# A change to a kernel

A Trainium2 kernel in raw Bass. Each change is traced through the code before it is run; then its result is given, and at the end why.

## The inputs

From the reference program:

~~~python
kernel_name = 'mk_sandwich_d1_jaxref_r8_9dc564'
~~~

The reference program's inputs, by name, type and shape:

~~~text
L0_attn_x: float32 [8, 256, 128]
L0_attn_W_qkv: float32 [128, 384]
L0_attn_b_qkv: float32 [384]
L0_attn_W_out: float32 [128, 128]
L0_attn_b_out: float32 [128]
L0_attn_rel_bias: float32 [257, 16]
L0_ffn_w1_w: float32 [512, 128]
L0_ffn_w1_s: float32 [512]
L0_ffn_w2_w: float32 [512, 128]
L0_ffn_w2_s: float32 [512]
L0_ffn_h1_w: float32 [512, 512]
L0_ffn_h1_s: float32 [512]
L0_ffn_h2_w: float32 [512, 512]
L0_ffn_h2_s: float32 [512]
L0_ffn_w3_w: float32 [128, 512]
L0_ffn_w3_s: float32 [128]
~~~

## The kernel

This version passes the check below. Parts that the changes do not touch are left out, as marked.

~~~python
import concourse.bass as bass
from concourse import mybir
from contextlib import ExitStack
F32 = mybir.dt.float32
F32R = mybir.dt.float32r
I32 = mybir.dt.int32
AX = mybir.AxisListType
ALU = mybir.AluOpType
ACT = mybir.ActivationFunctionType
B, S, D = 8, 256, 128
H, DK = 16, 8
HID = 512
P = 128
EPS = 1e-5
TOK = B * S
NT = TOK // P
TPB = S // P
# ... lines 18 to 21 left out
CH = 512
NCH = TOK // CH
TPC = CH // P
BPC = CH // S
NK = HID // P
PAIRS = H // 2
GROUPS = H // 4
HALF = H // 2
PARTS = 4
KROWS = PARTS * DK
VC = DK + 1
PRING = 4
RANGES = 2
RPAIRS = PAIRS // RANGES
W1, W2, W_H1, W_H2, W3 = 0, HID, 2 * HID, 2 * HID + NK * HID, 2 * HID + 2 * NK * HID
WCOLS = W3 + NK * D
# ... lines 38 to 41 left out
UNITS = ((0, 2), (2, 2), (4, 4), (8, 4), (12, 4))
# ... lines 43 to 49 left out
def windows(ap, start, step, count, width):
    return bass.AP(tensor=ap.tensor, offset=ap.offset + start, ap=[list(ap.ap[0]), [step, count], [1, width]])
def pair_windows(ap, s):
    return bass.AP(tensor=ap.tensor, offset=ap.offset + 2 * s * WIN,
                   ap=[list(ap.ap[0]), [WIN, 2], [P, 2], [1, S]])
def reverse(ap):
    n = ap.shape[-1]
    return bass.AP(tensor=ap.tensor, offset=ap.offset + n - 1, ap=[list(ap.ap[0]), [-1, n]])
# ... lines 58 to 64 stand in the diff
        def sb(name, shape, dt=F32):
            return ctx.enter_context(nc.sbuf_tensor(name, shape, dt))
        def sem(name):
            return ctx.enter_context(nc.semaphore(name))
        ident = sb("ident", [P, P])
        identr = sb("identr", [P, P], F32R)
        wq_sb = sb("wq_sb", [P, D])
        wk_sb = sb("wk_sb", [P, D])
# ... lines 73 to 78 stand in the diff
        stats = sb("stats", [P, TPC, 6])
        mv = sb("mv", [P, NT, 2])
        rstd = sb("rstd", [P, NT])
        mhalf = sb("mhalf", [P, TPC])
        table_loaded = sb("table_loaded", [P, 1])
        xn = sb("xn", [P, TPC, D])
        xT = sb("xT", [P, CH])
        z_parts = sb("z_parts", [P, 2, TOK], F32R)
        w_hi = sb("w_hi", [P, WCOLS], F32R)
        w_lo = sb("w_lo", [P, WCOLS])
        qk_parts = [view[:, 2 * CH * n:2 * CH * (n + 2)].rearrange("p (a i n) -> p a i n", a=2, i=2)
                    for view in (z_parts[:, :, :].rearrange("p a n -> p (a n)"), w_hi) for n in (0, 2)]
        def unit_of_parts(a, u):
            first, tiles = UNITS[u]
            at = first % TPC * P
# ... lines 94 to 99 stand in the diff
        room = sb("room", [P, max(rows_at + 4 * PAIRS * S, 2 * NK * CH * SLOTS)], F32R)
        table_hi = room[:, hi_at:lo_at].rearrange("p (h c) -> p h c", h=H)
        table_lo = room[:, lo_at:rows_at].rearrange("p (h c) -> p h c", h=2 * len(BY_PE))
        q_rows = room[:, rows_at:rows_at + 2 * PAIRS * S].rearrange("p (a h n) -> p a h n", a=2, h=PAIRS)
        k_rows = room[:, rows_at + 2 * PAIRS * S:rows_at + 4 * PAIRS * S].rearrange(
            "p (a h n) -> p a h n", a=2, h=PAIRS)
        ffn_parts = room[:, 0:2 * NK * CH * SLOTS].rearrange("p (q a k n) -> p q a k n", a=2, q=SLOTS, k=NK)
        vx = sb("vx", [P, NT, H, VC])
        mx = sb("mx", [P, RANGES, TPB, 2, RPAIRS])
        mrow = sb("mrow", [2 * RPAIRS, RANGES, S], F32R)
        zeros = sb("zeros", [2 * PAIRS, S], F32R)
        ones = sb("ones", [2 * PAIRS, S], F32R)
        blank = sb("blank", [P, P], F32R)
        ring = sb("ring", [P, PRING * 4 * S])
        probs = ring[:, :].rearrange("p (a k j n) -> p a k j n", a=PRING, k=2, j=2)
        xT_of = (ring[:, 0:S], ring[:, S:2 * S], ring[:, 4 * S:4 * S + CH], xT[:, :], xT[:, :])
# ... lines 116 to 125 left out
        w3s_sb = sb("w3s_sb", [P, 1])
        act_f = ring[:, 0:2 * NK * CH].rearrange("p (a k n) -> p a k n", a=2, k=NK)
        gate = raw[:, :, :].rearrange("p h c -> p (h c)")[:, 0:2 * CH].rearrange("p (a n) -> p a n", a=2)
        y3T = y_and_z[:, 0:CH]
        w_low_all_0 = xn[:, :, :].rearrange("p t d -> p (t d)")
        x_norm = (xn[:, 0:2, :], xn[:, 2:4, :], y_and_z[:, :].rearrange("p (t d) -> p t d", t=TPC), xn, xn)
        place = [ctx.enter_context(nc.psum_tensor(f"place{i}", [P, 2, 2 * S], F32)) for i in range(3)]
        pv = ctx.enter_context(nc.psum_tensor("pv", [P, 512], F32))
# ... lines 134 to 140 stand in the diff
        Y3_BANK, BACK_BANK = (5, 0), (1, 2)
        def max_tile(i):
            return place[1 + i % 2 if i < PAIRS else i % 3]
# ... lines 144 to 151 stand in the diff
        ident_loaded = sem("ident_loaded")
        qk_w_in = sem("qk_w_in")
        wv_in = sem("wv_in")
        bv_in = sem("bv_in")
        out_w_in = sem("out_w_in")
        raw_in = [sem(f"raw_in{s}") for s in range(PAIRS)]
# ... lines 158 to 160 left out
        blank_set = sem("blank_set")
        bq_scaled = sem("bq_scaled")
# ... lines 163 to 169 stand in the diff
        var_set = sem("var_set")
        rstd_set = sem("rstd_set")
        xn_set = sem("xn_set")
        xnT_ready = sem("xnT_ready")
        xT_set = sem("xT_set")
        q_ready = sem("q_ready")
        k_ready = sem("k_ready")
        v_ready = sem("v_ready")
        qk_hi_set = sem("qk_hi_set")
# ... lines 179 to 185 stand in the diff
        ms_ready = sem("ms_ready")
        ms_read = sem("ms_read")
        mT_ready = sem("mT_ready")
        mrow_set = sem("mrow_set")
# ... lines 190 to 241 left out
            return ffn_parts[:, slot, 0, k, :], ffn_parts[:, slot, 1, k, :]
        LAST = NCH - 1
# ... lines 244 to 254 stand in the diff
        WPIECES = WCOLS // WPIECE
        SPLIT_AT = ((), (0,), (1,), (2, 3), (4, 5, 6, 7), (8, 9, 10), (), ())
        def wait_gate_low(eng, c, k):
            eng.wait_ge((g_lo_pool, g_lo_dve)[k % 2], c * (NK // 2) + k // 2 + 1)
# ... lines 259 to 264 left out
        def wait_max_place(eng, i):
            if 2 <= i < PAIRS:
                eng.wait_ge(ms_read, i - 1)
            elif i == PAIRS:
                eng.wait_ge(ms_read, PAIRS)
            elif i > PAIRS:
# ... lines 271 to 289 stand in the diff
                                  ap=[[1, P], [EXT, 2], [1, WIN]])).then_inc(raw_in[s], 16)
        def send_mrow(eng, b, r):
            eng.wait_ge(mrow_set, b * RANGES + r + 1)
            for half in range(2):
                to = 64 * half + KROWS
                eng.dma_start(q_rows[to:to + 1, b % 2, r * RPAIRS:(r + 1) * RPAIRS, :].bitcast(F32),
                              mrow[half * RPAIRS:(half + 1) * RPAIRS, r, :].bitcast(F32)).then_inc(mrow_in[r], 16)
        @block.sync
        def _(sp):
            xv = x.rearrange("(t p) d -> p t d", p=P)
            def load_x(u):
                first, tiles = UNITS[u]
                sp.dma_start(xs[:, first:first + tiles, :], xv[:, first:first + tiles, :]).then_inc(x_in[u], 16)
            load_x(0)
            sp.dma_start(ident[:, :], ident_in).then_inc(ident_loaded, 16)
            load_x(1)
# ... lines 306 to 318 stand in the diff
                sp.dma_start(bass.AP(tensor=dram.tensor, offset=dram.offset + first * plane,
# ... lines 320 to 342 stand in the diff
                    for rows, dram, second in ((q_rows, q_dram, 0), (k_rows, k_dram, 1)):
                        for n in range(2):
                            to = 64 * half + n * 2 * DK
                            src = bass.AP(tensor=dram.tensor,
                                          offset=n * second * P * TOK + (half * HALF + first) * TOK + b * S,
                                          ap=[[H * TOK, 2 * DK], [TOK, pairs], [1, S]])
                            sp.dma_start(rows[to:to + 2 * DK, b % 2, first:first + pairs, :].bitcast(F32),
                                         src).then_inc(done, 16)
            def load_rows(b, r):
                if b % BPC == 0 and r == 0:
                    sp.wait_ge(parts_out[UNIT_OF[b]], PARTS_OUT)
                for half in range(2):
                    to = 64 * half + KROWS
# ... lines 356 to 373 stand in the diff
            matrices = ((W1, w1), (W2, w2), (W_H1, h1), (W_H2, h2), (W3, w3))
            for b in range(B):
                if b > 0:
                    send_mrow(sp, b, 1)
                if b == 1:
                    for dst, src in ((hs[:, 0, :], s1), (hs[:, 1, :], s2), (hs[:, 2, :], h1s), (hs[:, 3, :], h2s),
                                     (w3s_sb[:, :], w3s)):
                        sp.dma_start(dst, src).then_inc(scales_in, 16)
                if 1 <= b <= len(matrices):
                    at, src = matrices[b - 1]
                    sp.dma_start(w_lo[:, at:at + src.shape[-1]], src).then_inc(ffn_w_in[b - 1], 16)
                if b + 2 < B:
                    sp.wait_ge(st_ready, b * PAIRS + RPAIRS)
                    load_rows(b + 2, 0)
                if b == 0:
                    for dst, src in ((wo_sb[:, :], wo), (bo_bc[:, :], bo.broadcast_to((P, D)))):
                        sp.dma_start(dst, src).then_inc(out_w_in, 16)
# ... lines 391 to 395 left out
                if b + 2 < B:
                    sp.wait_ge(st_ready, b * PAIRS + PAIRS)
                    load_rows(b + 2, 1)
            ov = out.rearrange("(t p) d -> p t d", p=P)
            for c in range(NCH + 1):
                first, tiles = (c * TPC, TPC) if c < LAST else (LAST * TPC + (c - LAST) * TPB, TPB)
                sp.wait_ge(out_set, c + 1)
                sp.dma_start(ov[:, first:first + tiles, :], xs[:, first:first + tiles, :]).then_inc(out_done, 16)
            sp.wait_ge(out_done, (NCH + 1) * 16)
        @block.gpsimd
        def _(pool):
# ... lines 407 to 412 stand in the diff
                pool.wait_ge(var_set, n)
                nc.gpsimd.tensor_tensor(rstd[:, at:at + width], mv[:, at:at + width, 1], mhalf[:, 0:width],
                                        ALU.pow).then_inc(rstd_set, 1)
            def x_inv_std(u):
                inv_std(u + 1, UNITS[u][1], UNITS[u][0])
            def table_high(s):
                pool.wait_ge(raw_in[s], 16)
                nc.gpsimd.tensor_copy(table_hi[:, 2 * s:2 * s + 2, :],
                                      raw[:, 2 * s:2 * s + 2, :]).then_inc(table_hi_pool, 1)
# ... lines 422 to 432 stand in the diff
            x_inv_std(4)
            def split_weights(piece):
                pool.wait_ge(ffn_w_in[matrix_of(piece)], 16)
                if piece * WPIECE < 4 * CH:
                    pool.wait_ge(parts_out[3], PARTS_OUT)
                elif piece * WPIECE < 8 * CH:
                    pool.wait_ge(parts_out[4], PARTS_OUT)
# ... lines 440 to 445 left out
                nc.gpsimd.tensor_copy(w_hi[:, cols], w_lo[:, cols]).then_inc(w_hi_set, 1)
# ... lines 447 to 452 left out
                if last:
                    pool.wait_ge(v_ready, NU)
                is_0 = xT[:, :] if last else w_hi[:, WCOLS - WPIECE:WCOLS]
                nc.gpsimd.tensor_scalar(is_0, w_lo[:, cols], 0.0, None, ALU.is_equal).then_inc(w_low_is_0_set, 1)
                pool.wait_ge(w_low_is_0_set, piece + 1)
                nc.gpsimd.tensor_tensor(w_low_all_0, w_low_all_0, is_0 if last else is_0.bitcast(F32),
                                        ALU.mult).then_inc(w_low_all_0_set, 1)
# ... lines 460 to 484 left out
        def _(dve):
            nc.vector.memset(blank[:, :].bitcast(F32), 0.0).then_inc(blank_set, 1)
# ... lines 487 to 500 left out
            def x_moments(u):
                first, tiles = UNITS[u]
                dve.wait_ge(x_in[u], 16)
                moments(lambda t: xs[:, first + t, :], tiles, u * 2, first)
            def x_normalize(u):
                first, tiles = UNITS[u]
                dve.wait_ge(rstd_set, u + 1)
                if u >= 3:
                    dve.wait_ge(xnT_ready, 2 if u == 3 else 4)
                for t in range(tiles):
# ... lines 511 to 517 stand in the diff
                    in0=reverse_rows(src) if i == 0 else src, scalar=bq_sb[:, i:i + 1],
                    in1=qk_hi[u][:, i, :].bitcast(F32).rearrange("p (b n) -> p b n", n=S),
                    op0=ALU.add, op1=ALU.subtract).then_inc(qk_lo_set, 1)
            def keep_v(u):
                first, tiles = UNITS[u]
                dve.wait_ge(v_ready, u + 1)
                if u == 0:
                    dve.wait_ge(const_set, 2)
# ... lines 526 to 556 stand in the diff
                    mx[:, s // RPAIRS, :, :, s % RPAIRS].rearrange("p i k -> p k i"),
                    max_tile(b * PAIRS + s)[:, :, :].rearrange("p k (i n) -> p k i n", i=TPB),
                    AX.X, ALU.max, negate=True).then_inc(ms_read, 1)
            def write_bias(i):
                wait_score_place(dve, i)
                nc.vector.tensor_copy(score_tile(i)[:, :, :].rearrange("p k (j n) -> p k j n", j=2),
                                      pair_windows(raw[:, :, :], i % PAIRS)).then_inc(bias_set_dve, 1)
            base = POST_MOMENTS
            def weigh(b, it):
# ... lines 566 to 568 left out
                nc.vector.reciprocal(rsum[:, :], heads[:, :, DK]).then_inc(dve_order, 1)
                dve.wait_ge(dve_order, n)
                nc.vector.tensor_tensor(
                    on[:, it, :].rearrange("p (h d) -> p h d", h=H), heads[:, :, 0:DK],
                    rsum[:, :].rearrange("p (h o) -> p h o", o=1).broadcast_to((P, H, DK)),
                    ALU.mult).then_inc(on_set, 1)
# ... lines 575 to 600 left out
            def z_low(b):
                dve.wait_ge(z_hi_set, b + 1)
                tok = slice(b * S, (b + 1) * S)
                nc.vector.tensor_tensor(z_parts[:, 1, tok], misc[:, 0:S], z_parts[:, 0, tok].bitcast(F32),
# ... lines 605 to 610 stand in the diff
                dve.wait_ge(w_low_top_set, 1)
                nc.vector.tensor_scalar(w_low_top[:, :], w_low_top[:, :], 0.0, None,
# ... lines 613 to 616 left out
            for b in range(B):
                for s in range(PAIRS):
# ... lines 619 to 622 left out
                    if s + 2 in by_dve(b):
                        if b == 0:
                            dve.wait_ge(raw_in[s + 2], 16)
# ... lines 626 to 663 left out
            def gate_product(c, k):
# ... lines 665 to 669 left out
                nc.vector.scalar_tensor_tensor(
                    out=act_f[:, G_HALF[c], k, :], in0=bank[GBANK[k % 2][1]], scalar=hs[:, 1, k:k + 1],
                    in1=gate[:, k % 2, :], op0=ALU.mult, op1=ALU.mult).then_inc(gate_set, 1)
# ... lines 673 to 729 left out
            def end_norm(half):
                n, at = LAST + half, half * TPB
# ... lines 732 to 739 left out
                nc.vector.tensor_tensor(xc, xc, xn[:, at:at + TPB, :], ALU.add).then_inc(out_set, 1)
# ... lines 741 to 754 left out
                end_norm(half)
        @block.scalar
# ... lines 757 to 762 stand in the diff
            nc.scalar.activation(table_loaded[:, :], mhalf[:, 0:1], ACT.Exp)
            def keep_xT(u):
# ... lines 765 to 804 stand in the diff
                    act.wait_ge(pv_ready, b * GROUPS + ((s - PRING) // 2 + 1))
                nc.scalar.activation(probs[:, s % PRING, :, :, :].rearrange("p k j n -> p (k j n)"),
                                     score_tile(b * PAIRS + s)[:, :, :].rearrange("p k n -> p (k n)"),
                                     ACT.Exp).then_inc(exp_done, 1)
            def write_bias(i):
                wait_score_place(act, i)
                nc.scalar.copy(score_tile(i)[:, :, :].rearrange("p k (j n) -> p k j n", j=2),
                               pair_windows(raw[:, :, :], i % PAIRS)).then_inc(bias_set, 1)
            def keep_weighted(b, g):
                act.wait_ge(pv_ready, b * GROUPS + (g + 1))
                nc.scalar.copy(oT[:, b % 2, g, :], reverse(pv[:, 0:S])).then_inc(oT_set, 1)
            def keep_onT(b):
                act.wait_ge(onT_ready, b + 1)
                nc.scalar.copy(onT[:, :], misc[:, 0:S]).then_inc(onT_set, 1)
# ... lines 819 to 825 stand in the diff
                    ahead = b * PAIRS + s + 1
# ... lines 827 to 846 left out
                    if s == 6:
                        if b == 1:
                            keep_xT(4)
                        if b in (2, 3):
# ... lines 851 to 857 stand in the diff
            nc.scalar.activation(table_loaded[:, :], mhalf[:, 0:1], ACT.Silu)
            act.wait_ge(scales_in, 80)
            def gate_silu(c, k):
# ... lines 861 to 864 left out
                nc.scalar.activation(gate[:, k % 2, :], bank[GBANK[k % 2][0]], ACT.Silu,
                                     scale=hs[:, 0, k:k + 1]).then_inc(silu_done, 1)
            def gate_high(c, k):
                act.wait_ge(gate_set, c * NK + (k + 1))
                nc.scalar.copy(parts_of(G_SLOT[c], k)[0], act_f[:, G_HALF[c], k, :]).then_inc(g_hi_act, 1)
            def layer(c, i, outputs=range(NK)):
                ready, done, hi_set, slot, half, at = (
                    (a1_ready, a1_set, a1_hi_set, A1_SLOT, A1_HALF, A1_BANK),
                    (a2_ready, a2_set, a2_hi_set, A2_SLOT, A2_HALF, A2_BANK))[i]
                for k in outputs:
# ... lines 875 to 882 left out
                    nc.scalar.activation(tile, bank[at[c][k]], ACT.Gelu, scale=hs[:, 2 + i, k:k + 1]).then_inc(done, 1)
                    act.wait_ge(done, c * NK + (k + 1))
                    nc.scalar.copy(parts_of(slot[c], k)[0], tile).then_inc(hi_set, 1)
            def keep_y3T(c):
                act.wait_ge(y3_ready, c + 1)
                nc.scalar.mul(y3T[:, :], bank[7], w3s_sb[:, 0:1]).then_inc(y3T_set, 1)
            def keep_y3(c, first=False):
# ... lines 890 to 892 left out
                nc.scalar.copy(xn[:, :, :].rearrange("p t d -> p (t d)"), bank[7]).then_inc(y3_set, 1)
# ... lines 894 to 937 left out
        def _(pe):
            mm = nc.tensor.matmul
            def stream(o, weights, columns, count):
                for _ in range(count):
                    mm(o[:, 0:2 * P], weights[:, :], windows(columns[:, :], 0, 0, 2, P), start=True, stop=True,
                       skip_group_check=True)
# ... lines 944 to 951 stand in the diff
                mm(bank[(QBANK, KBANK)[i][u]][:, 0:UNITS[u][1] * P], w[:, :], xT_of[u], start=True,
# ... lines 953 to 959 stand in the diff
            stream(bank[3], blank, blank, 28)
# ... lines 961 to 999 stand in the diff
                        mm(max_tile(b * PAIRS + s)[:, half, it * S:(it + 1) * S],
# ... lines 1001 to 1010 stand in the diff
                              start=False, stop=True, skip_group_check=True)
                last.then_inc(ms_ready, 1)
            def maxima_T(b, r):
                pe.wait_ge(ms_read, b * PAIRS + RPAIRS * (r + 1))
                for it in range(TPB):
                    last = nc.tensor.transpose(misc[0:2 * RPAIRS, it * P:(it + 1) * P],
                                               mx[:, r, it, :, :].rearrange("p k s -> p (k s)"), ident[:, :])
                last.then_inc(mT_ready, 1)
            def scores(b, s):
                if s % RPAIRS == 0:
                    pe.wait_ge(mrow_in[s // RPAIRS], (b + 1) * MROW_DMAS * 16)
# ... lines 1022 to 1043 left out
            def weighted(b, g):
                pe.wait_ge(exp_done, b * PAIRS + (2 * g + 2))
                if g == 0:
                    pe.wait_ge(v_set, max(UNIT_OF[b] + 1, 3))
# ... lines 1048 to 1068 left out
            def project(b):
                pe.wait_ge(onT_set, b + 1)
                for it in range(TPB):
                    last = mm(misc[:, it * P:(it + 1) * P], onT[:, it * P:(it + 1) * P], wo_sb[:, :],
                              start=True, stop=True)
                last.then_inc(y_ready, 1)
            def norm_T(b):
                pe.wait_ge(z_set, b + 1)
# ... lines 1077 to 1095 stand in the diff
                    scores(b, s)
                    if more:
                        max_scores(b + 1, s)
                        max_bias(b + 1, s)
                    if s in BY_PE:
                        score_bias(b, s)
                    if s == 0:
                        if b > 0:
                            weighted(b - 1, GROUPS - 1)
# ... lines 1105 to 1111 stand in the diff
                            weighted(b, s // 2 - 1)
                    if b > 0:
                        if s == 1:
                            pe.wait_ge(mrow_set, b * RANGES + 2)
# ... lines 1116 to 1120 left out
                        if s == 4:
# ... lines 1122 to 1124 left out
                            if not more:
                                pe.wait_ge(y_read, b)
                                pe.wait_ge(w_low_top_set, 2)
                                mm(misc[0:1, 0:P], w_low_top[:, :], ident[:, :], start=True,
                                   stop=True).then_inc(w_low_row, 1)
                    if b == 0:
                        if s == 1:
                            pe.wait_ge(mrow_set, 2)
                            x_T(3)
                        if s == 2:
# ... lines 1135 to 1144 stand in the diff
                        if b == 1:
                            x_T(4)
                        if b == 2:
                            pe.wait_ge(xT_set, 5)
                        if b in (2, 3):
                            q_and_k(4, b - 2)
                        if b == 4:
                            v(4)
                    if s == 5 and more:
                        if b == 0:
                            pe.wait_ge(v_set, 4)
                        else:
                            pe.wait_ge(y_read, b)
                        maxima_T(b + 1, 0)
                    if s == 7 and b > 0 and more:
# ... lines 1160 to 1166 stand in the diff
                            pe.wait_ge(mrow_set, b * RANGES + 3)
                        norm_T(b - 1)
            weighted(B - 1, GROUPS - 1)
            def product(o, weight, x, exact, first=True, last=True):
                hi, lo = x
                w = w_hi[:, weight]
                mm(o, w, hi, start=first, stop=False)
# ... lines 1174 to 1180 left out
            def gate(c, k, exact):
# ... lines 1182 to 1187 left out
                product(bank[GBANK[k % 2][1]], columns(W2, 0, k, HID), zc, exact).then_inc(up_ready, 1)
# ... lines 1189 to 1221 left out
            def last_layer3(exact):
                pe.wait_ge(a2_set, 2 * NK + 3)
                def part(half, j):
# ... lines 1225 to 1232 left out
                for half in range(2):
                    part(half, NK - 1).then_inc(last_y3_ready[half], 1)
# ... lines 1235 to 1239 left out
            def last_tokens_back(half):
                pe.wait_ge(a2_set, 2 * NK + 4 + half)
                pe.wait_ge(last_y3T_set[half], 1)
                for t in range(TPB):
                    at = half * S + t * P
# ... lines 1245 to 1306 left out
def kernel(**inputs):
# ... lines 1308 to 1310 left out
    a = {k.removeprefix("L0_"): np.asarray(v) for k, v in inputs.items()}
    w = a["attn_W_qkv"]
    bqkv = a["attn_b_qkv"]
    rel = np.ascontiguousarray(a["attn_rel_bias"].T)[SLOT_HEAD]
    pad = ((0, 0), (P - 1, EXT - REL - (P - 1)))
    col = lambda v: v.reshape(-1, 1)
    by_dim = lambda m: m.reshape(-1, H, DK).transpose(0, 2, 1).reshape(-1, D)
# ... lines 1318 to 1327 stand in the diff
        "h1": weights(a["ffn_h1_w"]), "h1s": tiles(a["ffn_h1_s"]),
        "h2": weights(a["ffn_h2_w"]), "h2s": tiles(a["ffn_h2_s"]),
        "w3": weights(a["ffn_w3_w"]), "w3s": col(a["ffn_w3_s"]),
        "ident_in": np.eye(P, dtype=np.float32),
    }
    arrays = {k: np.ascontiguousarray(v) for k, v in arrays.items()}
# ... lines 1334 to 1339 left out
~~~

## The check

Each version is built for the chip and then run in the instruction-level simulator with its race detector on. The run must end, and the outputs must be finite and agree with the reference within bounds. A version can fail by a data race, a semaphore race, a deadlock, NaN or inf, wrong values, a read of memory that it has not written, or a refusal by the build. The simulator fills memory that was never written with NaN and refuses most reads of bytes that still belong to an earlier tile. The race detector takes semaphore waits and drains, with what follows from them, as order. Queue order serves between TensorE's matmuls and transposes, except in the row-tile case below; on another engine it does not order a compute instruction's write after an earlier compute instruction's read, whatever the distance. It also counts as data races, when nothing orders them, two engines on one PSUM bank and 32-partition quadrant, reads included; two matmuls from different row tiles of one tiling mode into one bank and quadrant; and two Pool instructions in which different Q7 cores both read or both write the same 16 partitions, the cores being counted from each operand's start partition. A wait on an engine's compute instruction covers its earlier compute instructions. Most reads of SBUF or PSUM bytes last written under another tensor's name are refused, padding included.

## Change 1, to the kernel above

~~~diff
--- before.py
+++ after.py
@@ -58,7 +58,7 @@
 def reverse_rows(ap):
     (row, m), (_, n) = ap.ap[1], ap.ap[2]
     return bass.AP(tensor=ap.tensor, offset=ap.offset + n - 1, ap=[list(ap.ap[0]), [row, m], [-1, n]])
-def build(nc, x, wq, wk, wv, bqk, bv, wo, bo, ext, w1, s1, w2, s2, h1, h1s, h2, h2s, w3, w3s,
+def build(nc, x, wq, wk, wv, bqk, brows, bv, wo, bo, ext, w1, s1, w2, s2, h1, h1s, h2, h2s, w3, w3s,
           ident_in, out):
     ctx = ExitStack()
     with ctx:
@@ -73,6 +73,9 @@
         wv_sb = sb("wv_sb", [P, D])
         wo_sb = sb("wo_sb", [P, D])
         bq_sb = sb("bq_sb", [P, 2])
+        brows_sb = sb("brows_sb", [P, 2, PAIRS + 1])
+        low_bias = sb("low_bias", [P, 2, PAIRS])
+        minus_ident = sb("minus_ident", [P, P], F32R)
         bv_bc = sb("bv_bc", [P, D])
         bo_bc = sb("bo_bc", [P, D])
         xs = sb("xs", [P, NT, D])
@@ -94,6 +97,8 @@
             return qk_parts[first // TPC][:, a, :, at:at + tiles * P]
         qk_hi = [unit_of_parts(0, u) for u in range(NU)]
         qk_lo = [unit_of_parts(1, u) for u in range(NU)]
+        row_w = w_lo[:, 0:2 * PAIRS * P].rearrange("p (a s n) -> p a s n", a=2, s=PAIRS)
+        taken = [qk_parts[0][:, n, :, 0:S] for n in range(2)]
         raw = sb("raw", [P, H, WIN])
         hi_at, lo_at = 0, H * WIN
         rows_at = lo_at + 2 * len(BY_PE) * WIN
@@ -134,7 +139,8 @@
         misc = ctx.enter_context(nc.psum_tensor("misc", [P, 512], F32))
         bank = [place[0][:, 0, :], place[0][:, 1, :], place[1][:, 0, :], place[1][:, 1, :],
                 place[2][:, 0, :], place[2][:, 1, :], pv[:, :], misc[:, :]]
-        TBANK, QBANK, KBANK, VBANK = (0, 4, 0, 7, 7), (1, 6, 1, 7, 7), (2, 7, 0, 7, 7), (3, 5, 6, 7, 7)
+        TBANK, QBANK, KBANK, VBANK = (7, 7, 6, 7, 7), (None, 5, 6, 7, 7), (None, 4, 7, 7, 7), (6, 6, 6, 7, 7)
+        T_AT, V_AT = (0, S, 0, 0, 0), (0, S, 0, 0, 0)
         GBANK = ((0, 1), (2, 3))
         A1_BANK = ((4, 5, 6, 0), (1, 2, 3, 4), (6, 4, 5, 0), (1, 2, 3, 6))
         A2_BANK = ((5, 6, 0, 1), (2, 3, 4, 5), (4, 5, 0, 1), (2, 3, 6, 4))
@@ -144,8 +150,6 @@
         def score_tile(i):
             return place[i % 3]
         SHARED = PAIRS - 2
-        q_first = nc.dram_tensor("q_first", (PARTS, P, S), F32, kind="Internal").ap()
-        k_first = nc.dram_tensor("k_first", (PARTS, P, S), F32, kind="Internal").ap()
         q_dram = nc.dram_tensor("q_parts", (2, P, TOK), F32, kind="Internal").ap()
         k_dram = nc.dram_tensor("k_parts", (3, P, TOK), F32, kind="Internal").ap()
         x_in = [sem(f"x_in{u}") for u in range(NU)]
@@ -163,7 +167,16 @@
         identr_set = sem("identr_set")
         ones_set = sem("ones_set")
         extra_in = sem("extra_in")
-        table_hi_set = sem("table_hi_set")
+        brows_in = sem("brows_in")
+        brows_scaled = sem("brows_scaled")
+        low_bias_set = sem("low_bias_set")
+        minus_set = sem("minus_set")
+        row_zeros = sem("row_zeros")
+        row_w_set = [sem(f"row_w_set{i}") for i in range(2)]
+        row_ready = sem("row_ready")
+        taken_set = sem("taken_set")
+        row_less = sem("row_less")
+        rows_set = sem("rows_set")
         table_hi_pool = sem("table_hi_pool")
         table_lo_set = sem("table_lo_set")
         dve_order = sem("dve_order")
@@ -179,7 +192,6 @@
         qk_lo_set = sem("qk_lo_set")
         v_set = sem("v_set")
         parts_out = [sem(f"parts_out{u}") for u in range(NU)]
-        first_rows_in = [sem(f"first_rows_in{r}") for r in range(RANGES)]
         second_rows_in = sem("second_rows_in")
         rows_in = [[sem(f"rows_in{r}{p}") for p in range(2)] for r in range(RANGES)]
         mrow_in = [sem(f"mrow_in{r}") for r in range(RANGES)]
@@ -244,11 +256,9 @@
         ZERO_DMAS = 2
         MROW_DMAS = 2
         PARTS_OUT = 4 * 16
-        FIRST_DMAS = 4
         SECOND_DMAS = 8
         ROW_DMAS = 8
         POST_MOMENTS = 2 * NU
-        TABLE_BY_ACT = 6
         scale = float(1.0 / DK ** 0.5)
         def matrix_of(piece):
             return sum(piece * WPIECE >= at for at in (W2, W_H1, W_H2, W3))
@@ -271,19 +281,13 @@
                 eng.wait_ge(exp_done, i - PAIRS)
         def wait_score_place(eng, i):
             if i == 0:
-                eng.wait_ge(qk_lo_set, 6)
+                eng.wait_ge(rows_set, 2 * PAIRS)
             elif i == 1:
                 eng.wait_ge(ms_read, PAIRS - 1)
             elif i + SHARED < B * PAIRS:
                 eng.wait_ge(ms_read, i + SHARED + 1)
             else:
                 eng.wait_ge(exp_done, i - 2)
-        def first_rows(eng, rows, dram, r):
-            for half in range(2):
-                src = bass.AP(tensor=dram.tensor, offset=(half * HALF + r * RPAIRS) * S,
-                              ap=[[H * S, KROWS], [S, RPAIRS], [1, S]])
-                eng.dma_start(rows[64 * half:64 * half + KROWS, 0, r * RPAIRS:(r + 1) * RPAIRS, :].bitcast(F32),
-                              src).then_inc(first_rows_in[r], 16)
         def load_table(eng, s):
             eng.dma_start(raw[:, 2 * s:2 * s + 2, :],
                           bass.AP(tensor=ext.tensor, offset=2 * s * EXT,
@@ -306,13 +310,16 @@
             load_table(sp, 0)
             load_x(2)
             load_table(sp, 1)
+            load_table(sp, 2)
             sp.wait_ge(ones_set, 2)
             for half in range(2):
                 to = 64 * half + KROWS
                 for rows, src in ((q_rows, zeros), (k_rows, ones)):
-                    sp.dma_start(rows[to:to + 1, :, :, :].bitcast(F32), src[:, :].bitcast(F32)).then_inc(extra_in, 16)
+                    sp.dma_start(rows[to:to + 1, 1, :, :].bitcast(F32), src[0:PAIRS, :].bitcast(F32)).then_inc(extra_in, 16)
+            load_table(sp, 3)
+            load_table(sp, 4)
             load_x(3)
-            load_table(sp, 2)
+            load_table(sp, 5)
             def store_twice(dram, first, step, src, done):
                 plane, row = dram.ap[0][0], dram.ap[1][0]
                 at = src.ap[0][0]
@@ -320,23 +327,17 @@
                                      ap=[[row, P], [step * plane, 2], [1, src.shape[-1]]]),
                              bass.AP(tensor=src.tensor, offset=src.offset,
                                      ap=[[at, P], [0, 2], [1, src.shape[-1]]])).then_inc(done, 16)
-            def store_first():
-                for i, (dram, hi_step) in enumerate(((q_first, 2), (k_first, 3))):
-                    sp.wait_ge(qk_hi_set, i + 1)
-                    store_twice(dram, 0, hi_step, qk_hi[0][:, i, :].bitcast(F32), parts_out[0])
-                    sp.wait_ge(qk_lo_set, i + 1)
-                    store_twice(dram, 1, 4 - hi_step if i else 2, qk_lo[0][:, i, :].bitcast(F32), parts_out[0])
             def store_parts(u):
                 first, tiles = UNITS[u]
                 tok = slice(first * P, (first + tiles) * P)
                 for i, dram in enumerate((q_dram, k_dram)):
-                    sp.wait_ge(qk_hi_set, u * 2 + i + 1)
+                    sp.wait_ge(qk_hi_set, (u - 1) * 2 + i + 1)
                     hi = qk_hi[u][:, i, :].bitcast(F32)
                     if i == 0:
                         sp.dma_start(dram[0, :, tok], hi).then_inc(parts_out[u], 16)
                     else:
                         store_twice(dram[:, :, tok], 0, 2, hi, parts_out[u])
-                    sp.wait_ge(qk_lo_set, u * 2 + i + 1)
+                    sp.wait_ge(qk_lo_set, (u - 1) * 2 + i + 1)
                     sp.dma_start(dram[1, :, tok], qk_lo[u][:, i, :].bitcast(F32)).then_inc(parts_out[u], 16)
             def row_dmas(b, first, pairs, done):
                 for half in range(2):
@@ -356,18 +357,10 @@
                     sp.dma_start(q_rows[to:to + 1, b % 2, r * RPAIRS:(r + 1) * RPAIRS, :].bitcast(F32),
                                  zeros[0:RPAIRS, :].bitcast(F32)).then_inc(rows_in[r][b % 2], 16)
                 row_dmas(b, r * RPAIRS, RPAIRS, rows_in[r][b % 2])
-            store_first()
-            sp.wait_ge(parts_out[0], PARTS_OUT)
-            first_rows(sp, q_rows, q_first, 0)
-            load_table(sp, 3)
             store_parts(1)
-            first_rows(sp, q_rows, q_first, 1)
-            first_rows(sp, k_rows, k_first, 1)
-            load_table(sp, 4)
-            load_table(sp, 5)
+            load_table(sp, 6)
             sp.wait_ge(parts_out[1], PARTS_OUT)
             row_dmas(1, 0, PAIRS, second_rows_in)
-            load_table(sp, 6)
             load_table(sp, 7)
             load_x(4)
             store_parts(2)
@@ -407,6 +400,7 @@
             nc.gpsimd.memset(mhalf[:, :], -0.5).then_inc(const_set, 1)
             nc.gpsimd.memset(zeros[:, :].bitcast(F32), 0.0).then_inc(ones_set, 1)
             nc.gpsimd.memset(ones[:, :].bitcast(F32), 1.0).then_inc(ones_set, 1)
+            nc.gpsimd.memset(row_w, 0.0).then_inc(row_zeros, 1)
             nc.gpsimd.memset(vx[:, :, :, DK:VC], 1.0).then_inc(const_set, 1)
             pool.wait_ge(const_set, 2)
             def inv_std(n, width, at=0):
@@ -422,11 +416,12 @@
             x_inv_std(0)
             x_inv_std(1)
             x_inv_std(2)
-            x_inv_std(3)
-            for s in range(TABLE_BY_ACT, PAIRS):
+            for s in range(PAIRS):
                 table_high(s)
+                if s == 3:
+                    x_inv_std(3)
             for i, s in enumerate(BY_PE):
-                pool.wait_ge(table_hi_pool, s - TABLE_BY_ACT + 1)
+                pool.wait_ge(table_hi_pool, s + 1)
                 nc.gpsimd.tensor_tensor(table_lo[:, 2 * i:2 * i + 2, :], raw[:, 2 * s:2 * s + 2, :],
                                         table_hi[:, 2 * s:2 * s + 2, :].bitcast(F32),
                                         ALU.subtract).then_inc(table_lo_set, 1)
@@ -511,7 +506,7 @@
                     last = normalize(x_norm[u][:, t, :], xs[:, first + t, :], t, first)
                 last.then_inc(xn_set, 1)
             def q_and_k_low(u, i):
-                dve.wait_ge(qk_hi_set, u * 2 + (i + 1))
+                dve.wait_ge(qk_hi_set, (u - 1) * 2 + (i + 1))
                 src = bank[(QBANK, KBANK)[i][u]][:, 0:UNITS[u][1] * P].rearrange("p (b n) -> p b n", n=S)
                 nc.vector.scalar_tensor_tensor(
                     out=qk_lo[u][:, i, :].rearrange("p (b n) -> p b n", n=S),
@@ -526,31 +521,41 @@
                     dve.wait_ge(bv_in, 16)
                 nc.vector.tensor_tensor(
                     vx[:, first:first + tiles, :, 0:DK],
-                    bank[VBANK[u]][:, 0:tiles * P].rearrange("p (t h d) -> p t h d", t=tiles, h=H),
+                    bank[VBANK[u]][:, V_AT[u]:V_AT[u] + tiles * P].rearrange("p (t h d) -> p t h d", t=tiles, h=H),
                     bv_bc[:, :].rearrange("p (o h d) -> p o h d", o=1, h=H).broadcast_to((P, tiles, H, DK)),
                     ALU.add).then_inc(v_set, 1)
+            def row_weights(i):
+                source = (wq_sb, wk_sb)[i][:, :].rearrange("p (d k s) -> p k s d", d=DK, k=2)
+                for half in range(2):
+                    to = row_w[:, i, :, 64 * half:64 * half + KROWS].rearrange("p s (a d) -> p s a d", a=PARTS)
+                    for part in range(PARTS):
+                        last = nc.vector.tensor_copy(to[:, :, part, :], source[:, half, :, :])
+                last.then_inc(row_w_set[i], 1)
             x_moments(0)
-            x_normalize(0)
             dve.wait_ge(qk_w_in, 48)
             nc.vector.tensor_scalar(wq_sb[:, :], wq_sb[:, :], scale, None, ALU.mult).then_inc(bq_scaled, 1)
             nc.vector.tensor_scalar(bq_sb[:, 0:1], bq_sb[:, 0:1], scale, None, ALU.mult).then_inc(bq_scaled, 1)
+            dve.wait_ge(row_zeros, 1)
+            dve.wait_ge(bq_scaled, 1)
+            row_weights(0)
+            x_normalize(0)
+            row_weights(1)
+            dve.wait_ge(brows_in, 16)
+            nc.vector.tensor_scalar(brows_sb[:, 0, 0:PAIRS], brows_sb[:, 0, 0:PAIRS], scale, None,
+                                    ALU.mult).then_inc(brows_scaled, 1)
+            dve.wait_ge(brows_scaled, 1)
+            nc.vector.tensor_tensor(low_bias[:, :, :], brows_sb[:, :, 0:PAIRS],
+                                    brows_sb[:, :, PAIRS:PAIRS + 1].broadcast_to((P, 2, PAIRS)),
+                                    ALU.mult).then_inc(low_bias_set, 1)
             x_moments(1)
             dve.wait_ge(ident_loaded, 16)
+            nc.vector.tensor_scalar(minus_ident[:, :], ident[:, :], -1.0, None, ALU.mult).then_inc(minus_set, 1)
             nc.vector.tensor_copy(identr[:, :], ident[:, :]).then_inc(identr_set, 1)
             x_normalize(1)
-            q_and_k_low(0, 0)
-            q_and_k_low(0, 1)
             x_moments(2)
             q_and_k_low(1, 0)
             q_and_k_low(1, 1)
             x_normalize(2)
-            keep_v(0)
-            keep_v(1)
-            x_moments(3)
-            x_normalize(3)
-            q_and_k_low(2, 0)
-            q_and_k_low(2, 1)
-            keep_v(2)
             def maxima(b, s):
                 dve.wait_ge(ms_ready, b * PAIRS + s + 1)
                 nc.vector.tensor_reduce(
@@ -605,6 +610,15 @@
                                         ALU.subtract).then_inc(z_lo_set, 1)
             for s in range(PAIRS):
                 maxima(0, s)
+                if s == 0:
+                    keep_v(0)
+                if s == 1:
+                    keep_v(1)
+                if s in (4, 5):
+                    q_and_k_low(2, s - 4)
+            keep_v(2)
+            x_moments(3)
+            x_normalize(3)
             def largest_low():
                 dve.wait_ge(w_low_all_0_set, WPIECES + 1)
                 nc.vector.tensor_reduce(w_low_top[:, :], w_low_all_0, AX.X, ALU.min).then_inc(w_low_top_set, 1)
@@ -757,6 +771,7 @@
         def _(act):
             for dst, src in ((wq_sb, wq), (wk_sb, wk), (bq_sb, bqk)):
                 act.dma_start(dst[:, :], src).then_inc(qk_w_in, 16)
+            act.dma_start(brows_sb[:, :, :].rearrange("p a s -> p (a s)"), brows).then_inc(brows_in, 16)
             act.dma_start(wv_sb[:, :], wv).then_inc(wv_in, 16)
             act.dma_start(bv_bc[:, :], bv.broadcast_to((P, D))).then_inc(bv_in, 16)
             act.wait_ge(const_set, 1)
@@ -765,40 +780,54 @@
                 act.wait_ge(xnT_ready, u + 1)
                 if u == 4:
                     act.wait_ge(v_ready, 4)
-                nc.scalar.copy(xT_of[u], bank[TBANK[u]][:, 0:UNITS[u][1] * P]).then_inc(xT_set, 1)
+                nc.scalar.copy(xT_of[u], bank[TBANK[u]][:, T_AT[u]:T_AT[u] + UNITS[u][1] * P]).then_inc(xT_set, 1)
             def q_and_k_high(u, i):
-                act.wait_ge((q_ready, k_ready)[i], u + 1)
+                act.wait_ge((q_ready, k_ready)[i], u)
                 src = bank[(QBANK, KBANK)[i][u]][:, 0:UNITS[u][1] * P].rearrange("p (b n) -> p b n", n=S)
                 nc.scalar.activation(qk_hi[u][:, i, :].rearrange("p (b n) -> p b n", n=S),
                                      reverse_rows(src) if i == 0 else src, ACT.Identity,
                                      bias=bq_sb[:, i:i + 1]).then_inc(qk_hi_set, 1)
-            def table_high(s):
-                act.wait_ge(raw_in[s], 16)
-                nc.scalar.copy(table_hi[:, 2 * s:2 * s + 2, :], raw[:, 2 * s:2 * s + 2, :]).then_inc(table_hi_set, 1)
+            def row_bank(s, i):
+                return bank[s % 2][:, i * S:(i + 1) * S]
+            def take(s):
+                act.wait_ge(row_ready, s + 1)
+                if s > 1:
+                    act.wait_ge(row_less, s - 1)
+                for i in range(2):
+                    nc.scalar.activation(taken[s % 2][:, i, :], row_bank(s, i), ACT.Identity,
+                                         scale=brows_sb[:, i, PAIRS:PAIRS + 1],
+                                         bias=low_bias[:, i, s:s + 1]).then_inc(taken_set, 1)
+            def keep_rows(s):
+                act.wait_ge(row_less, s + 1)
+                for i, rows in enumerate((q_rows, k_rows)):
+                    src = row_bank(s, i)
+                    nc.scalar.activation(rows[:, 0, s, :], reverse(src) if i == 0 else src, ACT.Identity,
+                                         bias=brows_sb[:, i, s:s + 1]).then_inc(rows_set, 1)
             keep_xT(0)
+            act.wait_ge(brows_scaled, 1)
+            act.wait_ge(low_bias_set, 1)
+            take(0)
+            keep_xT(1)
+            take(1)
+            keep_rows(0)
             act.wait_ge(bq_scaled, 2)
-            q_and_k_high(0, 0)
-            q_and_k_high(0, 1)
-            keep_xT(1)
             q_and_k_high(1, 0)
             q_and_k_high(1, 1)
-            table_high(0)
-            table_high(1)
-            keep_xT(2)
-            act.wait_ge(parts_out[0], PARTS_OUT)
-            first_rows(act, k_rows, k_first, 0)
-            q_and_k_high(2, 0)
-            q_and_k_high(2, 1)
-            for s in range(2, TABLE_BY_ACT - 1):
-                table_high(s)
+            keep_rows(1)
+            for s in range(2, PAIRS):
+                take(s)
+                keep_rows(s)
+                if s == 4:
+                    keep_xT(2)
             def minus_max(b, r):
                 act.wait_ge(mT_ready, b * RANGES + r + 1)
                 if b > 0:
                     act.wait_ge(mrow_in[r], b * MROW_DMAS * 16)
                 nc.scalar.copy(mrow[:, r, :], misc[0:2 * RPAIRS, 0:S]).then_inc(mrow_set, 1)
+            q_and_k_high(2, 0)
             minus_max(0, 0)
             send_mrow(act, 0, 0)
-            table_high(TABLE_BY_ACT - 1)
+            q_and_k_high(2, 1)
             def probabilities(b, s):
                 act.wait_ge(st_ready, b * PAIRS + (s + 1))
                 if not (b == 0 and s < PRING):
@@ -819,7 +848,6 @@
             def keep_zT(b):
                 act.wait_ge(zT_ready, b + 1)
                 nc.scalar.copy(z_parts[:, 0, b * S:(b + 1) * S], misc[:, 0:S]).then_inc(z_hi_set, 1)
-            act.wait_ge(v_ready, 3)
             write_bias(0)
             for b in range(B):
                 for s in range(PAIRS):
@@ -851,7 +879,7 @@
                             q_and_k_high(4, b - 2)
                     if s == 7 and b > 0 and b + 1 < B:
                         if b == 1:
-                            for u in range(3):
+                            for u in range(1, 3):
                                 act.wait_ge(parts_out[u], PARTS_OUT)
                         keep_zT(b - 1)
             keep_weighted(B - 1, GROUPS - 1)
@@ -944,8 +972,8 @@
             def x_T(u):
                 pe.wait_ge(xn_set, u + 1)
                 for t in range(UNITS[u][1]):
-                    last = nc.tensor.transpose(bank[TBANK[u]][:, t * P:(t + 1) * P], x_norm[u][:, t, :],
-                                               ident[:, :])
+                    at = T_AT[u] + t * P
+                    last = nc.tensor.transpose(bank[TBANK[u]][:, at:at + P], x_norm[u][:, t, :], ident[:, :])
                 last.then_inc(xnT_ready, 1)
             def q_and_k(u, i):
                 w, ready = ((wq_sb, q_ready), (wk_sb, k_ready))[i]
@@ -953,7 +981,8 @@
                    stop=True).then_inc(ready, 1)
             def v(u):
                 for t in range(UNITS[u][1]):
-                    last = mm(bank[VBANK[u]][:, t * P:(t + 1) * P], xT_of[u][:, t * P:(t + 1) * P], wv_sb[:, :],
+                    at = V_AT[u] + t * P
+                    last = mm(bank[VBANK[u]][:, at:at + P], xT_of[u][:, t * P:(t + 1) * P], wv_sb[:, :],
                               start=True, stop=True)
                 last.then_inc(v_ready, 1)
             pe.wait_ge(blank_set, 1)
@@ -961,39 +990,43 @@
             pe.wait_ge(ident_loaded, 16)
             x_T(0)
             stream(bank[5], blank, blank, 3)
+            def row_products(s):
+                if s > 1:
+                    pe.wait_ge(rows_set, 2 * (s - 1))
+                for i in range(2):
+                    if s == 0:
+                        pe.wait_ge(row_w_set[i], 1)
+                    last = mm(bank[s % 2][:, i * S:(i + 1) * S], row_w[:, i, s, :], xT_of[0], start=True, stop=False,
+                              skip_group_check=True)
+                last.then_inc(row_ready, 1)
+            def row_lows(s):
+                pe.wait_ge(taken_set, 2 * s + 2)
+                mm(bank[s % 2].rearrange("p (a n) -> p a n", a=2), minus_ident[:, :], taken[s % 2], start=False,
+                   stop=True, skip_group_check=True).then_inc(row_less, 1)
             pe.wait_ge(xT_set, 1)
-            pe.wait_ge(qk_w_in, 48)
-            pe.wait_ge(bq_scaled, 1)
-            q_and_k(0, 0)
-            q_and_k(0, 1)
-            pe.wait_ge(wv_in, 16)
-            v(0)
+            row_products(0)
             x_T(1)
-            stream(bank[5], blank, blank, 3)
+            pe.wait_ge(minus_set, 1)
+            row_products(1)
+            row_lows(0)
             pe.wait_ge(xT_set, 2)
             q_and_k(1, 0)
             q_and_k(1, 1)
+            row_lows(1)
+            pe.wait_ge(wv_in, 16)
+            v(0)
             v(1)
-            stream(bank[0], blank, blank, 8)
-            x_T(2)
-            stream(bank[4], blank, blank, 6)
-            pe.wait_ge(xT_set, 3)
-            pe.wait_ge(qk_lo_set, 1)
-            q_and_k(2, 0)
-            q_and_k(2, 1)
-            pe.wait_ge(qk_lo_set, 3)
-            v(2)
-            stream(bank[4], blank, blank, 26)
             def rows(r, b, half, s):
                 return r[64 * half:64 * half + KROWS + 1, b % 2, s, :]
             def max_scores(b, s):
                 if s % RPAIRS == 0:
-                    if b == 0:
-                        pe.wait_ge(first_rows_in[s // RPAIRS], FIRST_DMAS * 16)
-                    elif b == 1:
+                    if b == 1:
+                        pe.wait_ge(extra_in, 4 * 16)
                         pe.wait_ge(second_rows_in, SECOND_DMAS * 16)
                     else:
                         pe.wait_ge(rows_in[s // RPAIRS][b % 2], b // 2 * (ROW_DMAS + ZERO_DMAS) * 16)
+                if b == 0:
+                    pe.wait_ge(rows_set, 2 * s + 2)
                 wait_max_place(pe, b * PAIRS + s)
                 for it in range(TPB):
                     for half in range(2):
@@ -1001,10 +1034,8 @@
                            rows(q_rows, b, half, s)[:, it * P:(it + 1) * P], rows(k_rows, b, half, s),
                            start=(it == 0), stop=False, skip_group_check=True)
             def max_bias(b, s):
-                if b == 0 and s < TABLE_BY_ACT:
-                    pe.wait_ge(table_hi_set, s + 1)
-                elif b == 0:
-                    pe.wait_ge(table_hi_pool, s - TABLE_BY_ACT + 1)
+                if b == 0:
+                    pe.wait_ge(table_hi_pool, s + 1)
                 for half in range(2):
                     last = mm(max_tile(b * PAIRS + s)[:, half, :], identr[:, :],
                               windows(table_hi[:, 2 * s + half, :], 0, P, 2, S),
@@ -1077,19 +1108,28 @@
                 for it in range(TPB):
                     last = nc.tensor.transpose(misc[:, it * P:(it + 1) * P], z[:, it, :], ident[:, :])
                 last.then_inc(zT_ready, 1)
-            pe.wait_ge(qk_lo_set, 2)
-            pe.wait_ge(v_set, 1)
             pe.wait_ge(identr_set, 1)
-            pe.wait_ge(extra_in, 4 * 16)
             for s in range(PAIRS):
+                if s + 2 < PAIRS:
+                    row_products(s + 2)
                 if s == 1:
-                    pe.wait_ge(xT_set, 2)
+                    pe.wait_ge(qk_lo_set, 2)
+                max_scores(0, s)
+                if s + 2 < PAIRS:
+                    row_lows(s + 2)
+                max_bias(0, s)
+                if s == 3:
                     pe.wait_ge(v_set, 2)
-                max_scores(0, s)
-                max_bias(0, s)
-                if s == RPAIRS:
-                    pe.wait_ge(qk_lo_set, 4)
+                    x_T(2)
+                if s == 4:
+                    pe.wait_ge(xT_set, 3)
                     maxima_T(0, 0)
+                    q_and_k(2, 0)
+                if s == 6:
+                    pe.wait_ge(mrow_set, 1)
+                    q_and_k(2, 1)
+            pe.wait_ge(qk_lo_set, 3)
+            v(2)
             for b in range(B):
                 more = b + 1 < B
                 for s in range(PAIRS):
@@ -1105,7 +1145,7 @@
                         if b > 1:
                             pe.wait_ge(z_lo_set, b - 1)
                         if b == 0:
-                            pe.wait_ge(mrow_set, 1)
+                            pe.wait_ge(qk_lo_set, 4)
                         maxima_T(b, 1)
                     else:
                         if s % 2 == 0:
@@ -1135,10 +1175,10 @@
                             pe.wait_ge(xT_set, 4)
                             q_and_k(3, 0)
                         if s == 3:
-                            pe.wait_ge(qk_lo_set, 7)
+                            pe.wait_ge(qk_lo_set, 5)
                             q_and_k(3, 1)
                         if s == 4:
-                            pe.wait_ge(qk_lo_set, 8)
+                            pe.wait_ge(qk_lo_set, 6)
                             v(3)
                     if s == 6 and 1 <= b <= 4:
                         pe.wait_ge(mrow_set, b * RANGES + 3)
@@ -1160,7 +1200,7 @@
                         if b == 1:
                             pe.wait_ge(xT_set, 5)
                         elif b in (2, 3):
-                            pe.wait_ge(qk_lo_set, 7 + b)
+                            pe.wait_ge(qk_lo_set, 5 + b)
                         elif b == 4:
                             pe.wait_ge(v_set, 5)
                         else:
@@ -1318,10 +1358,23 @@
     by_slot = lambda m: m.reshape(-1, H, DK)[:, SLOT_HEAD].reshape(-1, D)
     tiles = lambda v: v.reshape(NK, P).T
     weights = lambda m: m.T.reshape(NK, P, -1).transpose(1, 0, 2).reshape(P, -1)
+    brows = np.zeros((P, 2, PAIRS), np.float32)
+    low_rows = np.zeros((P, 2, 1), np.float32)
+    lows = ((1, 3), (1, 2))
+    for i in range(2):
+        bias = bqkv[i * D:(i + 1) * D].reshape(2, PAIRS, DK)
+        for half in range(2):
+            for part in range(PARTS):
+                at = 64 * half + part * DK
+                brows[at:at + DK, i] = bias[half].T
+                low_rows[at:at + DK, i] = part in lows[i]
+        brows[[KROWS, 64 + KROWS], 1] = 1
+    brows = np.concatenate([brows, low_rows], axis=2).reshape(P, -1)
     arrays = {
         "x": a["attn_x"].reshape(TOK, D),
         "wq": by_dim(w[:, 0:D]), "wk": by_dim(w[:, D:2 * D]), "wv": by_slot(w[:, 2 * D:3 * D]),
-        "bqk": np.concatenate([by_dim(bqkv[None, 0:D]).T, by_dim(bqkv[None, D:2 * D]).T], axis=1), "bv": by_slot(bqkv[None, 2 * D:3 * D]),
+        "bqk": np.concatenate([by_dim(bqkv[None, 0:D]).T, by_dim(bqkv[None, D:2 * D]).T], axis=1),
+        "brows": brows, "bv": by_slot(bqkv[None, 2 * D:3 * D]),
         "wo": a["attn_W_out"].reshape(H, DK, D)[SLOT_HEAD].reshape(D, D), "bo": a["attn_b_out"][None, :],
         "ext": np.pad(rel, pad, mode="edge")[:, ::-1],
         "w1": a["ffn_w1_w"].T, "s1": tiles(a["ffn_w1_s"]), "w2": a["ffn_w2_w"].T, "s2": tiles(a["ffn_w2_s"]),
~~~

### Trace

1. The hunks, in order.
- `build` gains `brows`. New SBUF tensors are `brows_sb`, `low_bias` and `minus_ident` (F32R).
- Views: `row_w` over `w_lo[:, 0:2048]`; `taken` over unit 0's columns of `qk_parts[0]`, in `z_parts`.
- TBANK, QBANK, KBANK and VBANK are remapped, and `T_AT` and `V_AT` added. `q_first` and `k_first` go.
- Semaphores: `table_hi_set` and `first_rows_in` go; `brows_in`, `brows_scaled`, `low_bias_set`, `minus_set`, `row_zeros`, `row_w_set`, `row_ready`, `taken_set`, `row_less` and `rows_set` come.
- `wait_score_place(0)` moves to `rows_set`.
- sp: table loads reordered, extra rows only for parity 1, `store_first` removed, counts shifted by one unit.
- pool: memset of `row_w`, and all eight `table_high`.
- DVE: `row_weights`, bias scaling, `minus_ident`; `keep_v` and `q_and_k_low(2, *)` move among the maxima.
- ACT: `take` and `keep_rows`, banks 0 and 1.
- PE: `row_products`, `row_lows`, a new order before the main loop.
- Host: `brows` with 2*(8+1) columns.

2. Weights first. Pool runs `memset(row_w, 0.0).then_inc(row_zeros, 1)`; DVE does `dve.wait_ge(row_zeros, 1)` and `dve.wait_ge(bq_scaled, 1)`, then copies. For pair s and half, columns 64*half..64*half+31 hold four copies of the head's eight columns; the rest are zero. PE waits `row_w_set[i]` for each i at s=0, and a wait on the last copy covers the earlier ones. The later `w_lo` load at b=1 follows `send_mrow(sp, 1, 1)`, hence far later PE work. Initialisation and reuse both close.

3. Do the bias rows exist? `brows` is (128, 18). DVE waits `brows_in` 16, scales the q part, waits, and writes `low_bias`. ACT waits `brows_scaled` 1 and `low_bias_set` 1 before `take(0)`. Row 32 and row 96 get k bias 1 and q bias 0, so `keep_rows` supplies the extra rows for parity 0 itself. Parity 1 still has four DMAs on `extra_in`, awaited at b=1. Closed.

4. Do banks 0 and 1 rotate safely? `row_products(s)` for s>1 waits `rows_set` 2*(s-1). For s=2 that is 2, both writes of `keep_rows(0)`; for s=5, 8, those through `keep_rows(3)`; for s=7, 12, through `keep_rows(5)`. `take(s)` waits `row_ready` s+1; `row_lows(s)` waits `taken_set` 2s+2; `keep_rows(s)` waits `row_less` s+1. `taken[s % 2]` is rewritten only after `row_less` s-1. PE and ACT never overlap on a bank. No race here.

5. What do the two products leave in the bank? The lines are `mm(bank[s % 2][:, i * S:(i + 1) * S], row_w[:, i, s, :], xT_of[0], start=True, stop=False, skip_group_check=True)`. For s=0:
- i=0 writes columns 0..255 of bank 0 on 128 partitions, and sets their written-bits.
- i=1 writes columns 256..511, again with `start=True`. The Trainium skill's PSUM page states that a first matmul clears the bits of the whole 2 KiB bank on every quadrant it writes, whichever columns it writes. The q columns 0..255 keep their data but lose their bits.

Could something set those bits again before the next accumulation? Between `row_products(0)` and `row_lows(0)` PE issues `x_T(1)` (bank 7) and `row_products(1)` (bank 1). Neither touches bank 0.

6. `row_lows(0)` then issues one matmul over all 512 columns with `start=False`. On columns 256..511 the bit is set, so -taken is added to the k product. On columns 0..255 the bit is clear, so -taken overwrites the q product. `skip_group_check` alters no bit. `max_scores` itself, with two writes in one bank, uses `start=(it == 0)`, which respects this rule. The same happens for s=1..7, each `row_products(s)` being the last start in its bank before `row_lows(s)`.

7. The damage in numbers. Let p be the q product and b its bias. `take` gives hi(p+b) on parts 1 and 3, and 0 on parts 0 and 2. After the overwrite the q side holds -hi(p+b) on parts 1 and 3, and 0 on 0 and 2. `keep_rows` adds b: parts 0 and 2 become b, parts 1 and 3 become about -p. The k side is intact: hi on parts 0 and 3, low on 1 and 2. Their sum is about b·(k_hi+k_lo) - p·(k_hi+k_lo), that is (b-p)·k where (b+p)·k was due. The content part of every score of batch 0 comes out with the opposite sign. All values are finite; the maxima are taken from the same rows, so Exp does not overflow.

8. Does anything stop the run earlier? Deadlock: PE at s=3 waits `v_set` 2, given by DVE after `maxima(0, 1)`. At s=4 it waits `xT_set` 3, given by ACT after `keep_rows(4)`, whose `row_lows(4)` was issued at s=2. At s=6 it waits `mrow_set` 1; ACT first finishes `take(7)` and `keep_rows(7)`, fed by PE at s=5, then `q_and_k_high(2, 0)`, whose `q_ready` 2 comes from s=4. DVE's `q_and_k_low(2, 0)` waits `qk_hi_set` 3 from that same ACT instruction, and PE at s=6 needs only `ms_read` 5, already given by `maxima(0, 4)`. No cycle.

9. Other banks. q and k of unit 1 use banks 5 and 4, which are place[2]; `max_scores(0, 1)` into place[2] follows `pe.wait_ge(qk_lo_set, 2)`. Bank 6 goes from v(0) and v(1) to `x_T(2)` under `v_set` 2, then to q(2) after `xT_set` 3, then to v(2) after `qk_lo_set` 3. Bank 7 passes from `maxima_T(0, 0)` to k(2) under `mrow_set` 1, and to `maxima_T(0, 1)` under `qk_lo_set` 4. Closed.

10. `send_mrow(act, 0, 0)` overwrites row 32 and row 96 of parity 0, pairs 0..3. It waits `mrow_set` 1, itself an ACT instruction after those `keep_rows`, and the `max_scores` reads are behind `ms_read` 4. Closed. `taken` lies in z_parts columns that unit 1's parts do not touch, and `keep_zT(0)` is much later. Operands are legal: both `row_lows` operands are F32R, both `row_products` operands fp32.

11. Weighing: no earlier stop was found among races, waits or uninitialised reads. Step 6 is certain on every schedule, since matmuls run in program order. The forecast is finite wrong attention in batch 0, beyond the bounds.

Verdict before the run: it gives wrong values (chance of passing: 5 in 100).

### Result

The version deadlocked.

~~~text
DeadlockException: Deadlock detected!
simulate(): machine quiescent with 33 timeline(s) still parked — deadlock:
  core 0 I-1396: parked on SemWait { wait: SyncWait { sync_type: semaphore, id: 147, ant_name: Some("xnT_ready"), wait_mode: sem_ge_imm, wait_value: Some(3), wait_reg: None }, receive_overhead_ns: 8 }
  core 0 I-2205: parked on SemWait { wait: SyncWait { sync_type: semaphore, id: 138, ant_name: Some("taken_set"), wait_mode: sem_ge_imm, wait_value: Some(12), wait_reg: None }, receive_overhead_ns: 29 }
  core 0 I-335: parked on SemWait { wait: SyncWait { sync_type: semaphore, id: 144, ant_name: Some("var_set"), wait_mode: sem_ge_imm, wait_value: Some(4), wait_reg: None }, receive_overhead_ns: 35 }
[cut]
~~~

## Trying a fix

The cut message shows two cycles, and step 8 missed both. ACT waits `xnT_ready` 3 in `keep_xT(2)`, placed before `take(5)`. PE waits `taken_set` 12, 2*5+2, in `row_lows(5)` at s=3, before the `x_T(2)` that ACT needs. Pool waits `var_set` 4 in `x_inv_std(3)` after `table_high(3)`. `x_moments(3)` follows all maxima and `keep_v(2)`, while `max_bias(0, 4)` needs `table_high(4)`. The repair must place `keep_xT(2)` after `keep_rows(5)`, still ahead of PE's wait at s=4, and can place `x_inv_std(3)` after every `table_high`. Moving the two waiters leaves bank 6's handover alone. The deadlock also hides step 6's fault: the second `start=True` clears the q columns' bits, so only i=0 may start.

~~~diff
--- before.py
+++ after.py
@@ -419,6 +419,5 @@
             for s in range(PAIRS):
                 table_high(s)
-                if s == 3:
-                    x_inv_std(3)
+            x_inv_std(3)
             for i, s in enumerate(BY_PE):
                 pool.wait_ge(table_hi_pool, s + 1)
@@ -818,5 +817,5 @@
                 take(s)
                 keep_rows(s)
-                if s == 4:
+                if s == 5:
                     keep_xT(2)
             def minus_max(b, r):
@@ -997,5 +996,5 @@
                     if s == 0:
                         pe.wait_ge(row_w_set[i], 1)
-                    last = mm(bank[s % 2][:, i * S:(i + 1) * S], row_w[:, i, s, :], xT_of[0], start=True, stop=False,
+                    last = mm(bank[s % 2][:, i * S:(i + 1) * S], row_w[:, i, s, :], xT_of[0], start=(i == 0), stop=False,
                               skip_group_check=True)
                 last.then_inc(row_ready, 1)
~~~

`row_lows(5)` now gets `take(5)`, and `x_T(2)` feeds `keep_xT(2)` before `take(6)`. All tables finish before Pool waits for `x_moments(3)`, which needs no low table. The k product overwrites cleared columns, and `row_lows` then adds on both halves. The remaining risk is a hidden wait in the left-out lines, or a race or value fault that the deadlock covered. No printed count changes, so a pass is likelier than not. Chance of passing: 80 in 100.

The patched version passed the check.

The pass confirms the three hunks together, none proven alone; the patched version was not run on a chip. It cures both cycles and the lost bits. The message closes one cycle; Pool's second is read from the code. "must place `keep_xT(2)` after `keep_rows(5)`" is too strong: `x_T(2)` ahead of `row_lows(5)` would also serve. `table_lo` now waits behind `x_moments(3)`; `x_inv_std(3)` just before `x_inv_std(4)` would avoid that wait.

## Why change 1 failed

The deciding rule is that each engine's later instructions stay behind its unmet wait; the code gives their order. Before the change PE issued `x_T(2)` with no such handshake around it, and `x_moments(3)` stood ahead of all the maxima. The Trainium skill's page on debugging hangs names unsatisfiable semaphore waits as a cause of hangs, so a chip would hang too.

The trace in hindsight. Step 8 went wrong. It closed `xT_set` 3 with "given by ACT after `keep_rows(4)`" and never looked at what `keep_xT(2)` itself waits for, `act.wait_ge(xnT_ready, u + 1)`. It assumed that PE reaches s=4. No step traced Pool's `if s == 3: x_inv_std(3)` either, so "No cycle" and step 11's "no earlier stop was found" missed the result. Step 8's "`ms_read` 5, already given by `maxima(0, 4)`" does not hold in the failing version, since `maxima(0, 4)` needs `max_bias(0, 4)`, which stays behind Pool's wait.

Steps 5 and 6 name a second fault that the printed code and the PSUM page support. Its wrong values were not run: the deadlock came first, and the patched version already has `start=(i == 0)`.

To carry over. When a change adds handshakes between in-order engines, or moves a wait or its producer, write each engine's instruction list around that place, and follow every wait to its producer's place in that list. Include side work such as a transpose or a Pool statistic placed in the middle of a loop.
